# A change to a kernel

A Trainium2 kernel in raw Bass for eight cores. Each change is traced through the code before it is run; then its result is given, and at the end why.

## The inputs

From the reference program:

~~~python
kernel_name = 'mk_recurrent_d1_jaxref_1024_4e6351'
~~~

The reference program's inputs, by name, type and shape, before any split over the cores:

~~~text
L0_attn_x: float32 [2, 8192, 1024]
L0_attn_Wq: float32 [1024, 1024]
L0_attn_bq: float32 [1024]
L0_attn_Wk: float32 [1024, 1024]
L0_attn_bk: float32 [1024]
L0_attn_Wv: float32 [1024, 1024]
L0_attn_bv: float32 [1024]
L0_attn_Wo: float32 [1024, 1024]
L0_attn_bo: float32 [1024]
L0_ffn_W_fc: float32 [4096, 1024]
L0_ffn_ln_w: float32 [4096]
L0_ffn_ln_b: float32 [4096]
L0_ffn_W_proj: float32 [1024, 4096]
~~~

## The kernel

This version passes the check below. Parts that the changes do not touch are left out, as marked.

~~~python
import numpy as np
from contextlib import ExitStack
import ml_dtypes
import concourse.bass as bass
import concourse.mybir as mybir
F32 = mybir.dt.float32
BF16 = mybir.dt.bfloat16
AF = mybir.ActivationFunctionType
ALU = mybir.AluOpType
AXX = mybir.AxisListType.X
D = 1024
HP = 8
FF = 4096
HCN = FF // 128
SEQ = 8192
NG = SEQ // 512
OWN = SEQ // 4
LN_EPS = 1e-5
ABS_EPS = 1e-6
def build():
# ... lines 21 to 36 left out
    tabk = inp("tabk", [NG, 128, 4096], BF16)
# ... lines 38 to 47 left out
    def sb(name, shape, dt=F32):
        return es.enter_context(nc.sbuf_tensor(name, shape, dt))
    S = nc.alloc_semaphore
    identb = sb("identb", [128, 128], BF16)
    ones_f = sb("ones_f", [128, 128])
    epscol = sb("epscol", [128, 1])
    ones_b = sb("ones_b", [128, 128], BF16)
# ... lines 55 to 68 left out
    pb = [es.enter_context(nc.psum_tensor(f"pb{i}", [128, 512], F32)) for i in range(4)]
    esA = ExitStack()
    sbA = lambda name, shape, dt=F32: esA.enter_context(nc.sbuf_tensor(name, shape, dt))
    ind_s = sbA("ind_s", [128, 1024], BF16)
    sq = [sbA(f"sq{i}", [128, 1024], BF16) for i in range(2)]
    kr = [sbA(f"kr{i}", [128, 1024], BF16) for i in range(2)]
    kab = [sbA(f"kab{i}", [128, 1024], BF16) for i in range(2)]
    Vst = [sbA(f"Vst{i}", [128, 8 * 4 * 192], BF16) for i in range(2)]
    Wv_sb = sbA("Wv_sb", [128, 8 * D], BF16)
    xnT = [sbA(f"xnT{i}", [128, 8 * 512], BF16) for i in range(2)]
    Wq_sb = sbA("Wq_sb", [128, 8 * D], BF16)
    xo = [sbA(f"xo{i}", [128, 8 * 512], BF16) for i in range(2)]
    xt = sbA("xt", [128, 4 * D])
    Wk_sb = sbA("Wk_sb", [128, 8 * D], BF16)
    gt = [sbA(f"gt{i}", [128, D]) for i in range(2)]
    xnb = [sbA(f"xnb{i}", [128, D], BF16) for i in range(2)]
    gjunk = sbA("gjunk", [128, D], BF16)
# ... lines 86 to 91 stand in the diff
    rst = [sbA(f"rst{i}", [128, 4]) for i in range(2)]
    esA.close()
    esW = ExitStack()
    acc1 = esW.enter_context(nc.sbuf_tensor("acc1", [128, D], F32))
    acc0 = esW.enter_context(nc.sbuf_tensor("acc0", [128, D], F32))
    zb = [esW.enter_context(nc.sbuf_tensor(f"zb{i}", [128, D], F32)) for i in range(3)]
    wo_sb = esW.enter_context(nc.sbuf_tensor("wo_sb", [128, 8 * D], BF16))
    esB = ExitStack()
# ... lines 100 to 111 left out
    cx = [sbB(f"cx{i}", [128, 512]) for i in range(2)]
    ey = [sbB(f"ey{i}", [128, 512]) for i in range(2)]
    esB.close()
    esD = ExitStack()
    sbD = lambda name, shape, dt=F32: esD.enter_context(nc.sbuf_tensor(name, shape, dt))
    wpp = sbD("wpp", [128, HCN * D], BF16)
    hT = [sbD(f"hT{i}", [128, HCN * 256], BF16) for i in range(2)]
    t1 = [sbD(f"t1{i}", [128, 512]) for i in range(2)]
# ... lines 120 to 126 stand in the diff
    negmu = sbD("negmu", [128, 16])
    varc = sbD("varc", [128, 16])
    rstdc = sbD("rstdc", [128, 16])
    bob = sbD("bob", [128, D])
    esD.close()
    esW.close()
    s_const = S("const_by_gpsimd")
    q_const = S("q_const")
    q_c0 = S("q_const_of_projections")
# ... lines 136 to 146 left out
    s_xo = S("own_xnT_kept")
    q_xn = S("q_xn")
    q_tab = [S("q_tab0"), S("q_tab1")]
    s_k = S("qk_projected")
    s_kev = S("qk_copied")
    s_m = S("rope_products")
    s_rope = S("rotated")
    s_sq = S("squared")
# ... lines 155 to 161 stand in the diff
    q_g = [S("q_g0"), S("q_g1")]
    s_gabs = S("gabs_summed")
    s_gd = S("gamma_dve")
    s_gp = S("gamma_pe")
    s_bd = S("bound_dve")
    s_bp = S("bound_pe")
    s_ba = S("bound_act")
    q_kv = [S(f"q_kv{i}") for i in range(4)]
# ... lines 170 to 174 left out
    s_ue = S("unit_copied")
# ... lines 176 to 193 left out
    s_hqa = S("h2_summed")
    s_hr = S("h_sums_folded")
# ... lines 196 to 198 left out
    s_sd = S("h_stats_dve")
# ... lines 200 to 207 left out
    KU = lambda g, p: 4 * g + 4 * (g // 4) + p
# ... lines 209 to 212 left out
    G0 = [0]
    for q, s in UNITS:
        G0.append(G0[-1] + NST[s])
    NSTEP = G0[-1]
# ... lines 217 to 221 left out
    STEPS = [(u, q, s, parts) for u, (q, s) in enumerate(UNITS) for parts in parts_of(s)]
# ... lines 223 to 228 left out
    for G in range(NSTEP):
        u, k = STEPS[G][0], G - G0[STEPS[G][0]]
        at = G + 2 if u == 0 else max(G + 2, G0[u] + 4 + k // 2)
        AV1[at].append(G)
        AV2[at + 1].append(G)
    NB = 4 * HCN
# ... lines 235 to 237 left out
    for G in range(NSTEP):
        k, n = G - G0[STEPS[G][0]], FILL[-1]
        if G < hold or k < 2 or 4 <= k < 7 or len(STEPS[G][3]) == 2:
            more = 0
        elif k < 4:
            more = 2 * k - 2
        else:
            more = 2 if n % 16 < 8 or n % 8 in (0, 3, 6) else 1
        more = min(more, 8 - n % 8, 8 * (NB + 1) - n)
        FILL.append(n + more)
        if more and (n + more) % 8 == 0:
# ... lines 249 to 255 left out
    for u in range(31):
        at = max(at, G0[u + 1] + 2)
# ... lines 258 to 262 left out
    for G in range(NSTEP):
# ... lines 264 to 267 left out
        if not todo:
# ... lines 269 to 271 left out
            elif np_ < HCN and np_ < nf:
# ... lines 273 to 277 left out
        PREP[G] = todo.pop(0)
        if not todo:
            ends.append(G)
    assert len(ORDER) == 64 and not todo
    TILE_AT = [ORDER.index(j) for j in range(64)]
    FREE_AT = {G0[4 * q + 3] + min(16 * r + 15, NST[3] - 1): (q + 1, r) for q in range(7) for r in range(4)}
    tr_ps = [psS[0][:, 0:512].bitcast(BF16), psS[0][:, 512:1024].bitcast(BF16)]
# ... lines 285 to 294 stand in the diff
        e.wait_ge(s_ind, NU)
        e.wait_ge(s_vev, 8 * NG)
        e.wait_ge(s_xo, NG)
        e.wait_ge(s_gabs, 64)
# ... lines 299 to 306 stand in the diff
    def attn_over(e):
        e.wait_ge(s_pv, NSTEP)
        e.wait_ge(s_nr, 12 * 32)
    def ffn1_over(e):
        e.wait_ge(s_f, 4 * HCN)
        e.wait_ge(s_zc, 4 * HCN)
        for i in range(4):
# ... lines 314 to 318 left out
    def sync_program(e):
# ... lines 320 to 324 left out
        def load_tab(t):
            s, r = divmod(t, 5)
            if t >= 2:
                e.wait_ge(s_rope, 4 * (t - 1))
            src = tabq[s] if r == 4 else tabk[4 * s + r]
            e.dma_start(out=tab[t % 2][:], in_=src).then_inc(q_tab[t % 2], 16)
        def store_k(g, p):
# ... lines 332 to 338 stand in the diff
                        in_=Vst[g % 2][:].rearrange("p (q c v) -> p q c v", q=8, c=4)).then_inc(q_vo[g % 2], 16)
        for sub in range(4):
            load_x(0, sub)
        e.dma_start(out=bkc[:], in_=bk_c).then_inc(q_c0, 16)
        e.dma_start(out=bqc[:], in_=bq_c).then_inc(q_c0, 16)
        load_tab(0)
        e.dma_start(out=ind_s[:], in_=ind_i).then_inc(q_c0, 16)
        for sub in range(4):
            load_x(1, sub)
        load_tab(1)
        for g in range(NG):
            t = g + g // 4
            store_k(g, 0)
            if g + 2 < NG:
# ... lines 353 to 355 left out
            if g + 2 < NG:
# ... lines 357 to 362 left out
            if g == NG - 1:
# ... lines 364 to 377 left out
                        in_=K_dram[q, :, 2048 * r:2048 * (r + 1)]).then_inc(q_kv[r], 16)
            e.dma_start(out=Vsb[:, 16 * 192 * r:16 * 192 * (r + 1)],
                        in_=V_dram[q, :, 16 * 192 * r:16 * 192 * (r + 1)]).then_inc(q_kv[r], 16)
        e.wait_ge(s_xn, 4 * NG)
        e.wait_ge(s_tr, 4 * NG)
        e.wait_ge(s_k, KU(NG - 1, 3) + 1)
        e.wait_ge(s_gabs, 64)
# ... lines 385 to 392 stand in the diff
        for tt in range(4):
            e.dma_start(out=xn5[:, 4096 * tt:4096 * (tt + 1)], in_=xn_dram[tt]).then_inc(q_xt, 16)
        for G in range(NSTEP):
            for n in BLOCKS_AT.get(G, []):
                hc, tt = divmod(n, 4)
                e.wait_ge(s_zc, n + 1)
                e.dma_start(out=z_dram[hc, :, tt * 512:(tt + 1) * 512], in_=zst[n % 4][:]).then_inc(q_z[n % 4], 16)
# ... lines 400 to 422 left out
    def gpsimd_program(e):
# ... lines 424 to 435 left out
        e.memset(ones_f[:], 1.0)
        e.memset(ones_b[:], 1.0)
# ... lines 438 to 445 left out
        for g in range(NG):
            s, k = divmod(g, 4)
# ... lines 448 to 451 left out
            e.tensor_copy(out=xo[s % 2][:].rearrange("p (f t) -> p f t", f=8)[:, :, 128 * k:128 * (k + 1)],
                          in_=xnT[g % 2][:].rearrange("p (f t) -> p f t", f=8)[:, :, 0:128]).then_inc(s_xo, 1)
# ... lines 454 to 481 left out
        def load_z(k):
            b, i = divmod(k, 8)
# ... lines 484 to 492 left out
    def tensor_program(e):
        e.wait_ge(s_const, 2)
        def transpose_x(g, sub):
# ... lines 496 to 499 left out
            for fc in range(8):
                tr = e.transpose(tr_ps[w % 2][:, fc * 128:(fc + 1) * 128], xnb[w % 2][:, fc * 128:(fc + 1) * 128],
                                 identb[:])
            tr.then_inc(s_tr, 1)
        def project_k(g, p):
            u = KU(g, p)
            if p == 0:
                e.wait_ge(s_xev, 4 * (g + 1))
            if g == 0:
                e.wait_ge(q_wk[p], 16)
            if u:
                e.wait_ge(s_kev, 2 * (u - 1) if p == 0 and g % 4 == 0 else 2 * u)
            for ab, bank in ((0, kA), (1, kB)):
                for fc in range(8):
                    c = fc * D + 256 * p + 128 * ab
                    mm = e.matmul(bank, Wk_sb[:, c:c + 128], xnT[g % 2][:, fc * 512:(fc + 1) * 512],
                                  start=(fc == 0), stop=(fc == 7))
            mm.then_inc(s_k, 1)
        def project_q(s, p):
            u = QU(s, p)
            banks = (kA, kB) if p % 2 == 0 else (v0[:], v1[:])
            if p == 0:
                e.wait_ge(s_xo, 4 * (s + 1))
                e.wait_ge(q_wq, 16)
                e.wait_ge(s_kev, 2 * u)
            elif p == 1:
                e.wait_ge(s_vev, 8 * (4 * s + 4) if s < 3 else 8 * (NG - 1))
            else:
                e.wait_ge(s_kev, 2 * (u - 1))
            for ab in range(2):
                for fc in range(8):
                    c = fc * D + 256 * p + 128 * ab
                    mm = e.matmul(banks[ab], Wq_sb[:, c:c + 128], xo[s % 2][:, fc * 512:(fc + 1) * 512],
                                  start=(fc == 0), stop=(fc == 7))
            mm.then_inc(s_k, 1)
        def project_v(g, sub):
# ... lines 536 to 550 stand in the diff
        def norms(u, p, bank):
            e.wait_ge(s_sq, u + 1)
            e.matmul(bank[:], ind_s[:, 128 * p:128 * (p + 1)], sq[u % 2][:, 0:512], start=(p == 0), stop=False)
            e.matmul(bank[:], ind_s[:, 512 + 128 * p:512 + 128 * (p + 1)], sq[u % 2][:, 512:1024],
# ... lines 555 to 568 stand in the diff
            if p == 1:
# ... lines 570 to 577 stand in the diff
        for g in range(2, NG - 1):
            project_k(g, 0)
            if g % 4 == 0:
                norms(QU(g // 4 - 1, 2), 2, qu)
# ... lines 582 to 598 stand in the diff
                s = g // 4
                project_q(s, 0)
                norms(KU(g, 3), 3, ku)
                project_q(s, 1)
                project_q(s, 2)
                if s:
                    e.wait_ge(s_uq, 2 * s)
                norms(QU(s, 0), 0, qu)
# ... lines 607 to 620 stand in the diff
        project_q(3, 3)
        norms(QU(3, 1), 1, qu)
        project_v(g, 0)
        norms(QU(3, 2), 2, qu)
        project_v(g, 1)
        norms(QU(3, 3), 3, qu)
        project_v(g, 2)
        e.wait_ge(s_bd, 2)
        e.matmul(pb[2][:, 0:16], ones_f[0:16, :], udiag[:], start=True, stop=True).then_inc(s_bp, 1)
        e.wait_ge(s_gd, 1)
        e.matmul(pb[3][:, 0:2], ones_f[:], gs2[:], start=True, stop=True).then_inc(s_gp, 1)
        project_v(g, 3)
        e.wait_ge(s_xev, 4 * NG)
        e.wait_ge(s_kev, 2 * NU)
        def scores(G):
# ... lines 636 to 641 stand in the diff
            qc = q * OWN + s * 512
            for kc, a, o in parts:
                w = 512 - 128 * a
                e.matmul(b[:, o:o + w], Ksb[0:64, 128 * kc:128 * (kc + 1)], Q_sb[0:64, qc + 128 * a:qc + 512],
                         start=True, stop=True)
                mm = e.matmul(b[:, 512 + o:512 + o + w], Ksb[64:128, 128 * kc:128 * (kc + 1)],
                              Q_sb[64:128, qc + 128 * a:qc + 512], start=True, stop=True, tile_position=(64, 0))
            mm.then_inc(s_S, 1)
        def weigh(H, kind, second):
            u, q, s, parts = STEPS[H]
            if not second:
                if H == 0:
                    e.wait_ge(s_vev, 8 * NG)
# ... lines 655 to 658 left out
                if H == G0[u] and u:
                    e.wait_ge(s_ue, u)
            P = Pb[H % 5]
            first = H == G0[u] and not second
            for n, (kc, a, o) in enumerate(parts):
                last = H == G0[u + 1] - 1 and second and n == len(parts) - 1
# ... lines 665 to 668 left out
                if kind == 0:
                    e.matmul(oA, wA[0:64], pA[0:64], start=first, stop=last)
                    mm = e.matmul(oB, wB[64:128], pB[64:128], start=first, stop=last, tile_position=(64, 0))
                else:
                    e.matmul(oB, wB[0:64], pB[0:64], start=first, stop=last)
                    mm = e.matmul(oA, wA[64:128], pA[64:128], start=first, stop=last, tile_position=(64, 0))
            mm.then_inc(s_pv if second else s_r1, 1)
        def ffn_low(n, fc):
            hc, tt = divmod(n, 4)
            if fc == 0:
# ... lines 679 to 687 left out
            mm = e.matmul(fps[n % 2][:], wfc[hc % 3][0:64, fc * 128:(fc + 1) * 128],
                          xn5[0:64, tt * 4096 + fc * 512:tt * 4096 + (fc + 1) * 512], start=(fc == 0), stop=False)
            if fc == 7:
                mm.then_inc(s_fl, 1)
        def ffn_high(n, fc):
            hc, tt = divmod(n, 4)
            if fc == 0:
                e.wait_ge(s_fl, n + 1)
            mm = e.matmul(fps[n % 2][:], wfc[hc % 3][64:128, fc * 128:(fc + 1) * 128],
                          xn5[64:128, tt * 4096 + fc * 512:tt * 4096 + (fc + 1) * 512], start=False, stop=(fc == 7),
                          tile_position=(64, 0))
            if fc == 7:
                mm.then_inc(s_f, 1)
        def ffn_slot(k):
            m, fc = divmod(k, 8)
            if m < NB:
                ffn_low(m, fc)
            if m:
                ffn_high(m - 1, fc)
        def c_row(i):
# ... lines 708 to 713 left out
            e.matmul(fps[i % 2][:], ones_f[:], a[:, 512 * (i % 2):512 * (i % 2) + 512],
                     start=True, stop=True).then_inc(s_cp, 1)
        for G in range(NSTEP + 4):
# ... lines 717 to 720 left out
            elif AV1[G] + AV2[G] and AV2[G - 1]:
# ... lines 722 to 732 left out
        def out_proj(k):
            tc, half = divmod(k, 2)
            if k == 0:
                e.wait_ge(q_wo, 16)
            if k % 8 == 0:
                e.wait_ge(s_nr, 12 * (28 + tc // 4 + 1))
            if k >= 2:
                e.wait_ge(s_o, 4 * (k - 2) + 2)
            for cc in range(8):
                mm = e.matmul(wop[half], Q_sb[:, cc * OWN + tc * 128:cc * OWN + (tc + 1) * 128],
                              wo_sb[:, cc * D + half * 512:cc * D + (half + 1) * 512],
                              start=(cc == 0), stop=(cc == 7))
            mm.then_inc(s_wo, 1)
        def ffn_out(k, groups):
            tc, half = divmod(k, 2)
            b = tc // 2
            if groups[0] == 0:
                if k == 0:
                    e.wait_ge(q_w2, 16 * 8)
                if k < 2:
                    e.wait_ge(s_cc, k + 3)
                if k >= 4:
                    e.wait_ge(s_t, 2 * (k - 4) + 1)
            for i in groups:
                if k % 4 == 0:
                    e.wait_ge(s_gelu, 8 * b + i + 1)
                for hc in range(4 * i, 4 * i + 4):
                    c = hc * 256 + (tc % 2) * 128
                    mm = e.matmul(ops[k % 4], hT[b % 2][:, c:c + 128],
                                  wpp[:, hc * D + half * 512:hc * D + (half + 1) * 512],
                                  start=(hc == 0), stop=(hc == HCN - 1))
# ... lines 764 to 819 stand in the diff
            e.wait_ge(s_mv, 4 * (g + 1))
            if g:
                e.wait_ge(s_rst, g)
            if g >= 2:
                e.wait_ge(s_xn, 4 * (g - 1))
            e.activation(out=lnv[:], in_=mv[g % 2][:].rearrange("p (s k) -> p s k", k=2)[:, :, 1], func=AF.Ln,
                         bias=epscol[:]).then_inc(s_lnv, 1)
            e.wait_ge(s_lnv, g + 1)
            e.activation(out=rst[g % 2][:], in_=lnv[:], func=AF.Exp, scale=-0.5).then_inc(s_rst, 1)
        def copy_x(g, sub):
            w = 4 * g + sub
            e.wait_ge(s_tr, w + 1)
            if sub == 0 and g >= 2:
                e.wait_ge(s_xo, g - 1)
            e.copy(out=xnT[g % 2][:].rearrange("p (f t) -> p f t", f=8)[:, :, sub * 128:(sub + 1) * 128],
                   in_=tr_ps[w % 2].rearrange("p (f t) -> p f t", f=8)).then_inc(s_xev, 1)
        def copy_qk(u, p, banks, bias):
            e.wait_ge(s_k, u + 1)
            if u >= 2:
                e.wait_ge(s_m, u - 1)
            for ab in range(2):
                e.activation(out=kab[u % 2][:, 512 * ab:512 * (ab + 1)], in_=banks[ab], func=AF.Identity,
                             bias=bias[:, 2 * p + ab:2 * p + ab + 1]).then_inc(s_kev, 1)
        def copy_v(g, sub):
            v = 4 * g + sub
# ... lines 845 to 854 stand in the diff
                e.wait_ge(s_gabs, j)
            e.activation(out=gjunk[:], in_=gt[j % 2][:], func=AF.Abs, accum_out=gsum[:, j:j + 1]).then_inc(s_gabs, 1)
        rstd(0)
        for sub in range(4):
            copy_x(0, sub)
        e.wait_ge(q_c0, 16 * 3)
        e.wait_ge(s_const, 3)
        copy_qk(KU(0, 0), 0, (kA, kB), bkc)
        rstd(1)
        for p in range(1, 4):
            copy_qk(KU(0, p), p, (kA, kB), bkc)
        for sub in range(4):
# ... lines 867 to 876 stand in the diff
        for g in range(2, NG - 1):
            js = list(GABS[g])
            copy_qk(KU(g, 0), 0, (kA, kB), bkc)
            rstd(g + 1)
# ... lines 881 to 896 stand in the diff
            if g % 4 == 3:
                for p in range(4):
                    copy_qk(QU(g // 4, p), p, (kA, kB) if p % 2 == 0 else (v0[:], v1[:]), bqc)
        g = NG - 1
        for p in range(4):
            copy_qk(KU(g, p), p, (kA, kB), bkc)
        for p in range(4):
            copy_qk(QU(3, p), p, (kA, kB) if p % 2 == 0 else (v0[:], v1[:]), bqc)
        for sub in range(3):
            copy_v(g, sub)
# ... lines 907 to 910 left out
        copy_v(NG - 1, 3)
        e.wait_ge(s_tr, 4 * NG)
# ... lines 913 to 915 left out
        for G in range(NSTEP):
# ... lines 917 to 922 left out
        def gelu(k):
            b, i = divmod(k, 8)
            h = hT[b % 2][:, 1024 * i:1024 * (i + 1)]
            e.wait_ge(q_zb[k % 3], 16 * (k // 3 + 1))
            if i == 0 and b >= 2:
                e.wait_ge(s_pj, 4 * (b - 1))
                e.wait_ge(s_ha, 8 * (b - 1))
            e.activation(out=h, in_=zb[k % 3][:], func=AF.Gelu).then_inc(s_gelu, 1)
            if k == 0:
                e.wait_ge(s_pv, NSTEP)
            if k >= 2:
                e.wait_ge(s_hqa, k - 1)
            e.wait_ge(s_gelu, k + 1)
            e.activation(out=hsq[k % 2][:], in_=h, func=AF.Square).then_inc(s_hsq, 1)
        def rstd_h(b):
            e.wait_ge(s_sd, 4 * (b + 1))
            e.activation(out=varc[:, 2 * b:2 * b + 2], in_=varc[:, 2 * b:2 * b + 2], func=AF.Ln,
                         bias=epscol[:]).then_inc(s_sa, 1)
            e.wait_ge(s_sa, 2 * b + 1)
            e.activation(out=rstdc[:, 2 * b:2 * b + 2], in_=varc[:, 2 * b:2 * b + 2], func=AF.Exp,
                         scale=-0.5).then_inc(s_sa, 1)
        def gate(k):
            tc, half = divmod(k, 2)
            e.wait_ge(s_t, 2 * k + 2)
            if half == 0 and tc >= 2:
                e.wait_ge(q_y[tc % 2], 16 * (tc // 2))
            e.activation(out=out[tc % 2][:, 512 * half:512 * (half + 1)], in_=t1[k % 2][:], func=AF.Tanh,
                         scale=0.5).then_inc(s_si, 1)
        for k in range(8):
# ... lines 952 to 972 stand in the diff
            for sub in range(4):
                w = 4 * g + sub
                e.wait_ge(q_x[sub], 16 * (g + 1))
                if w >= 4:
                    e.wait_ge(s_mv, w - 3)
                for hf in range(2):
                    e.bn_stats(out=bst[:, 12 * sub + 6 * hf:12 * sub + 6 * hf + 6],
                               in_=xt[:, sub * D + 512 * hf:sub * D + 512 * (hf + 1)]).then_inc(s_bst, 1)
            for sub in range(4):
                w = 4 * g + sub
                e.wait_ge(s_bst, 2 * w + 2)
                if sub == 0 and g >= 2:
                    e.wait_ge(s_rst, g - 1)
                e.bn_aggr(out=mv[g % 2][:, 2 * sub:2 * sub + 2],
                          in_=bst[:, 12 * sub:12 * sub + 12]).then_inc(s_mv, 1)
# ... lines 988 to 994 left out
        def rotate(u, p, t, dst):
            k = kab[u % 2]
            tp = tab[t % 2][:, 1024 * p:1024 * (p + 1)]
            if p == 0:
                e.wait_ge(q_tab[t % 2], 16 * (t // 2 + 1))
            e.wait_ge(s_kev, 2 * u + 2)
            if u:
                e.wait_ge(s_rope, u)
            e.tensor_mul(pa[:].rearrange("p (k t) -> p k t", k=2),
                         k[:, 0:512].rearrange("p (k t) -> p k t", k=1).broadcast_to([128, 2, 512]),
                         tp.rearrange("p (k t) -> p k t", k=2))
            e.tensor_mul(pbb[:, 0:512], k[:, 512:1024], tp[:, 512:1024])
            e.tensor_mul(pbb[:, 512:1024], k[:, 512:1024], tp[:, 0:512]).then_inc(s_m, 1)
            e.wait_ge(s_m, u + 1)
            e.tensor_sub(dst, pa[:].rearrange("p (k t) -> p k t", k=2),
                         pbb[:].rearrange("p (k t) -> p k t", k=2)).then_inc(s_rope, 1)
            e.wait_ge(s_rope, u + 1)
            if u >= 2:
                e.wait_ge(s_ind, u - 1)
# ... lines 1014 to 1022 stand in the diff
        def max_k(g):
            e.wait_ge(s_ind, KU(g, 3) + 1)
            e.reduce_max(uacc[:, 2:3], ku[0:16, :], axis=AXX).then_inc(s_uk, 1)
            e.wait_ge(s_uk, 2 * g + 1)
            e.tensor_max(uacc[:, 0:1], uacc[:, 0:1], uacc[:, 2:3]).then_inc(s_uk, 1)
        def max_q(s):
            e.wait_ge(s_ind, QU(s, 3) + 1)
# ... lines 1030 to 1032 left out
        stats(0)
        for sub in range(4):
            normalise(0, sub)
        stats(1)
# ... lines 1037 to 1044 left out
        stats(2)
# ... lines 1046 to 1054 left out
        for g in range(2, NG):
            more = g + 1 < NG
            if more:
                stats(g + 1)
# ... lines 1059 to 1063 left out
            if more:
# ... lines 1065 to 1067 left out
            if more:
# ... lines 1069 to 1079 left out
        e.wait_ge(s_uk, 2 * NG)
# ... lines 1081 to 1087 left out
        e.reduce_max(bias8[:], pb[2][:, 0:16].rearrange("p (q h) -> p q h", h=2), axis=AXX).then_inc(s_bd, 1)
        e.wait_ge(s_gp, 1)
        e.tensor_scalar(out=thr[:, 0:2], in0=pb[3][:, 0:2], scalar1=0.5 / (D * FF), scalar2=0.5 * ABS_EPS,
# ... lines 1091 to 1096 left out
        def ternary(n, i):
# ... lines 1098 to 1106 left out
            elif i == 1:
                e.tensor_scalar(out=tb[:], in0=wfb[b][:], scalar1=thr[:, 2 + w:3 + w], scalar2=None,
                                op0=ALU.is_lt).then_inc(s_tn, 1)
            elif i == 2 and w == 0:
# ... lines 1111 to 1114 left out
            elif i == 2:
                e.wait_ge(s_tn, c + 2)
                e.tensor_sub(ta[:], ta[:], tb[:]).then_inc(s_tn, 1)
            elif i == 3:
# ... lines 1119 to 1124 left out
            elif i == 4:
# ... lines 1126 to 1131 left out
        def unit_copy(u):
            e.wait_ge(s_pv, G0[u + 1])
# ... lines 1134 to 1136 left out
            e.tensor_copy(out=ey[u % 2][:], in_=cB[:]).then_inc(s_ue, 1)
        def unit_end(u, i):
            q, s = UNITS[u]
            x, y, r = cx[u % 2], ey[u % 2], rs[u % 2]
            k, step = divmod(i - 2, 3)
            c = slice(128 * k, 128 * (k + 1))
            qc = q * OWN + s * 512 + 128 * k
            if i == 0:
                e.wait_ge(s_ue, u + 1)
                e.tensor_copy(out=r[0:64, :], in_=x[64:128, :])
                e.tensor_copy(out=r[64:128, :], in_=y[0:64, :]).then_inc(s_sh, 1)
            elif i == 1:
                e.wait_ge(s_sh, 2 * u + 1)
                e.tensor_copy(out=x[64:128, :], in_=y[64:128, :]).then_inc(s_sh, 1)
            elif step == 0:
                e.wait_ge(s_sh, 2 * u + 2)
                e.reciprocal(out=r[:, c], in_=r[:, c]).then_inc(s_nr, 1)
            elif step == 1:
# ... lines 1155 to 1159 left out
        def ffn_copy(n):
            e.wait_ge(s_f, n + 1)
            if n >= 4:
                e.wait_ge(q_z[n % 4], 16 * (n // 4))
            e.tensor_copy(out=zst[n % 4][:], in_=fps[n % 2][:]).then_inc(s_zc, 1)
        def c_copy(i):
            a = (acc1, acc0)[i // 2]
            e.wait_ge(s_cp, i + 1)
# ... lines 1168 to 1174 stand in the diff
            if u and G == G0[u] + 1:
                unit_copy(u - 1)
            if DIAG[G]:
                kc, a, o = parts[-1]
                i, np2 = parts[0][0] % 4, len(parts)
                e.wait_ge(s_ex, G + 1)
                P = Pb[G % 5][:].rearrange("p (h t) -> p h t", h=2)
                if np2 == 1:
                    P = P[:, :, 0:128]
                    m = masks[:, 128 * i:128 * (i + 1)].rearrange("p (h t) -> p h t", h=1).broadcast_to([128, 2, 128])
                elif a == 3:
# ... lines 1186 to 1203 left out
        def add_h(k):
            b, i = divmod(k, 8)
            h = hT[b % 2][:, 1024 * i:1024 * (i + 1)]
            e.wait_ge(s_gelu, k + 1)
            if i == 0:
                if b:
                    e.wait_ge(s_hr, 2 * b)
                e.tensor_copy(out=hs[:], in_=h).then_inc(s_ha, 1)
            else:
                e.wait_ge(s_ha, k)
                e.tensor_add(hs[:], hs[:], h).then_inc(s_ha, 1)
        def fold(b):
            e.wait_ge(s_ha, 8 * (b + 1))
            if b:
# ... lines 1218 to 1233 stand in the diff
            c = slice(512 * half, 512 * (half + 1))
            t = t1[k % 2]
            e.wait_ge(s_pj, k + 1)
            if k % 4 == 0:
                e.wait_ge(s_sa, 2 * (tc // 2 + 1))
            if k >= 2:
                e.wait_ge(s_o, 4 * (k - 1))
            e.scalar_tensor_tensor(out=t[:], in0=acc1[:, c], scalar=negmu[:, tc:tc + 1], in1=ops[k % 4],
                                   op0=ALU.mult, op1=ALU.add).then_inc(s_t, 1)
            e.wait_ge(s_t, 2 * k + 1)
            e.scalar_tensor_tensor(out=t[:], in0=t[:], scalar=rstdc[:, tc:tc + 1], in1=acc0[:, c],
                                   op0=ALU.mult, op1=ALU.add).then_inc(s_t, 1)
        def gate_out(k):
            tc, half = divmod(k, 2)
            c = slice(512 * half, 512 * (half + 1))
            o, t = out[tc % 2], t1[k % 2]
            e.wait_ge(s_si, k + 1)
            e.scalar_tensor_tensor(out=o[:, c], in0=o[:, c], scalar=1.0, in1=t[:],
                                   op0=ALU.add, op1=ALU.mult).then_inc(s_o, 1)
            e.wait_ge(s_wo, k + 1)
            e.wait_ge(s_o, 4 * k + 1)
            e.tensor_add(t[:], wop[half], bob[:, c]).then_inc(s_o, 1)
            e.wait_ge(s_o, 4 * k + 2)
            e.tensor_mul(o[:, c], o[:, c], t[:]).then_inc(s_o, 1)
            if half == 0:
                e.wait_ge(q_f[tc % 2], 16 * (tc // 2 + 1))
            e.wait_ge(s_o, 4 * k + 3)
            e.scalar_tensor_tensor(out=o[:, c], in0=o[:, c], scalar=0.5, in1=xf[tc % 2][:, c],
                                   op0=ALU.mult, op1=ALU.add).then_inc(s_o, 1)
        for k in range(8):
            add_h(k)
        fold(0)
# ... lines 1266 to 1288 stand in the diff
        block.sync(sync_program)
        block.tensor(tensor_program)
        block.scalar(scalar_program)
        block.vector(vector_program)
        block.gpsimd(gpsimd_program)
    es.close()
    return nc
BF = ml_dtypes.bfloat16
def kv_rows(m):
    rows = []
    for g in range(NG):
# ... lines 1300 to 1302 left out
def own_rows(m):
    return np.concatenate([np.arange((4 * g + m) * 128, (4 * g + m + 1) * 128) for g in range(NG)])
# ... lines 1305 to 1307 left out
def rope_tables(pos):
    i = np.arange(D // 2, dtype=np.float32)
    fc = np.power(np.float32(10000.0), -2.0 * i / np.float32(D)).astype(np.float32)
    n = len(pos) // 512
    ang = pos.astype(np.float32)[None, :] * fc[:, None]
    cs = np.stack([np.cos(ang), np.sin(ang)], axis=0).reshape(2, 4, 128, n, 512)
    return np.ascontiguousarray(cs.transpose(3, 2, 1, 0, 4)).reshape(n, 128, 4096).astype(BF)
def prep_core(inp, c):
    b, m = divmod(c, 4)
# ... lines 1317 to 1353 left out
def kernel(**inputs):
# ... lines 1355 to 1357 left out
    res = run_bass_kernel_spmd(nc, in_maps, core_ids=list(range(8)))
    out = np.zeros((2, SEQ, D), np.float32)
    for c in range(8):
        b, m = divmod(c, 4)
        out[b][own_rows(m)] = res.results[c]["y"]
    return out
~~~

## The check

Each version is built for the chip and then run in the instruction-level simulator with its race detector on. The run must end, and the outputs must be finite and agree with the reference within bounds. A version can fail by a data race, a semaphore race, a deadlock, NaN or inf, wrong values, a read of memory that it has not written, or a refusal by the build. The simulator fills memory that was never written with NaN and refuses most reads of bytes that still belong to an earlier tile. The race detector takes semaphore waits and drains, with what follows from them, as order. Queue order serves between TensorE's matmuls and transposes, except in the row-tile case below; on another engine it does not order a compute instruction's write after an earlier compute instruction's read, whatever the distance. It also counts as data races, when nothing orders them, two engines on one PSUM bank and 32-partition quadrant, reads included; two matmuls from different row tiles of one tiling mode into one bank and quadrant; and two Pool instructions in which different Q7 cores both read or both write the same 16 partitions, the cores being counted from each operand's start partition. A wait on an engine's compute instruction covers its earlier compute instructions. Most reads of SBUF or PSUM bytes last written under another tensor's name are refused, padding included.

## Change 1, to the kernel above

~~~diff
--- before.py
+++ after.py
@@ -86,6 +86,7 @@
     pa = sbA("pa", [128, 1024], BF16)
     pbb = sbA("pbb", [128, 1024], BF16)
     tab = [sbA(f"tab{i}", [128, 4096], BF16) for i in range(2)]
+    kr += [sbA(f"kr{i}", [128, 1024], BF16) for i in (2, 3)]
     bst = sbA("bst", [128, 4 * 2 * 6])
     mv = [sbA(f"mv{i}", [128, 8]) for i in range(2)]
     lnv = sbA("lnv", [128, 4])
@@ -120,7 +121,7 @@
     hsq = [sbD(f"hsq{i}", [128, D], BF16) for i in range(2)]
     hs = sbD("hs", [128, D])
     hs1 = sbD("hs1", [128, 256])
-    hq1 = sbD("hq1", [128, 512])
+    hq1 = sbD("hq1", [128, 256])
     xf = [sbD(f"xf{i}", [128, D]) for i in range(2)]
     out = [sbD(f"out{i}", [128, D]) for i in range(2)]
     meanc = sbD("meanc", [128, 16])
@@ -155,7 +156,7 @@
     s_ind = S("norms_summed")
     s_uk = S("k_norms_maxed")
     s_uq = S("q_norms_maxed")
-    q_ko = [S("q_ko0"), S("q_ko1")]
+    q_ko = [S(f"q_ko{i}") for i in range(4)]
     s_v = S("v_projected")
     s_vev = S("v_copied")
     q_vo = [S("q_vo0"), S("q_vo1")]
@@ -285,10 +286,13 @@
     kA, kB = psS[1][:, 0:512], psS[1][:, 512:1024]
     v0, v1 = pb[0], pb[1]
     ku, qu = pb[2], pb[3]
+    def v_banks(g, sub):
+        return (kA, kB) if g == NG - 1 and sub % 2 else (v0[:], v1[:])
     cA, cB = pb[0], pb[1]
     fps = [pb[2], pb[3]]
     ops = [pb[2][:], pb[3][:], psS[0][:, 0:512], psS[0][:, 512:1024]]
-    stp, sqp = pb[0], pb[1][:, 0:512]
+    sqp = [pb[0][:, 0:256], pb[1][:, 0:256]]
+    stp = [pb[0][:, 256:260], pb[1][:, 256:260]]
     wop = [psS[1][:, 0:512], psS[1][:, 512:1024]]
     GABS = [range(0)] * 2 + [range(5 * (g - 2), min(5 * (g - 1), 64)) for g in range(2, NG)]
     def proj_over(e):
@@ -299,8 +303,8 @@
         e.wait_ge(s_uk, 2 * NG)
         e.wait_ge(s_bd, 4)
         e.wait_ge(s_gd, 3)
-        e.wait_ge(q_ko[0], 16 * 32)
-        e.wait_ge(q_ko[1], 16 * 32)
+        for i in range(4):
+            e.wait_ge(q_ko[i], 16 * NG)
         e.wait_ge(q_vo[0], 16 * 8)
         e.wait_ge(q_vo[1], 16 * 8)
         e.wait_ge(q_xn, 16 * 4)
@@ -332,7 +336,7 @@
             n = 4 * g + p
             e.wait_ge(s_rope, KU(g, p) + 1)
             e.dma_start(out=K_dram.rearrange("(r f) p c -> f p r c", f=4)[p][:, :, g * 512:(g + 1) * 512],
-                        in_=kr[n % 2][:].rearrange("p (r c) -> p r c", r=2)).then_inc(q_ko[n % 2], 16)
+                        in_=kr[n % 4][:].rearrange("p (r c) -> p r c", r=2)).then_inc(q_ko[n % 4], 16)
         def store_v(g):
             e.wait_ge(s_vev, 8 * (g + 1))
             e.dma_start(out=V_dram.rearrange("q p (c v) -> p q c v", v=192)[:, :, 4 * g:4 * g + 4, :],
@@ -385,8 +389,9 @@
         for r in range(4):
             if r == 3:
                 store_v(NG - 1)
+            for i in range(4):
+                e.wait_ge(q_ko[i], 16 * 4 * (r + 1))
             for i in range(2):
-                e.wait_ge(q_ko[i], 16 * 8 * (r + 1))
                 e.wait_ge(q_vo[i], 16 * 2 * (r + 1))
             load_kv(0, r)
         proj_over(e)
@@ -536,15 +541,17 @@
             v = 4 * g + sub
             if v == 0:
                 e.wait_ge(q_wv, 16)
-            if v:
+            if g == NG - 1:
+                e.wait_ge(s_vev, 2 * (v - 1) if sub else 2 * v)
+            elif v:
                 e.wait_ge(s_vev, 2 * v)
             if sub == 0 and g and g % 4 == 0:
                 e.wait_ge(s_kev, 2 * (QU(g // 4 - 1, 3) + 1))
             if sub == 0 and g == NG - 1:
                 e.wait_ge(s_kev, 2 * (QU(3, 3) + 1))
             for fc in range(8):
-                for half, bank in ((0, v0), (1, v1)):
-                    mm = e.matmul(bank[:], xnT[g % 2][:, fc * 512 + sub * 128:fc * 512 + (sub + 1) * 128],
+                for half, bank in enumerate(v_banks(g, sub)):
+                    mm = e.matmul(bank, xnT[g % 2][:, fc * 512 + sub * 128:fc * 512 + (sub + 1) * 128],
                                   Wv_sb[:, fc * D + 512 * half:fc * D + 512 * (half + 1)],
                                   start=(fc == 0), stop=(fc == 7))
             mm.then_inc(s_v, 1)
@@ -555,14 +562,16 @@
                      start=False, stop=(p == 3)).then_inc(s_ind, 1)
         for sub in range(4):
             transpose_x(0, sub)
-        for p in range(4):
-            project_k(0, p)
-            if p == 1:
-                e.wait_ge(q_c0, 16 * 3)
-            if p:
-                norms(KU(0, p - 1), p - 1, ku)
+        project_k(0, 0)
+        project_k(0, 1)
+        project_k(0, 2)
+        e.wait_ge(q_c0, 16 * 3)
+        norms(KU(0, 0), 0, ku)
+        project_k(0, 3)
+        norms(KU(0, 1), 1, ku)
         for sub in range(4):
             transpose_x(1, sub)
+        norms(KU(0, 2), 2, ku)
         norms(KU(0, 3), 3, ku)
         for p in range(4):
             project_k(1, p)
@@ -570,8 +579,7 @@
                 e.wait_ge(s_uk, 2)
             if p:
                 norms(KU(1, p - 1), p - 1, ku)
-        for sub in range(4):
-            project_v(0, sub)
+            project_v(0, p)
         for sub in range(4):
             transpose_x(2, sub)
             project_v(1, sub)
@@ -582,17 +590,17 @@
             project_v(g, 0)
             norms(*((QU(g // 4 - 1, 3), 3, qu) if g % 4 == 0 else (KU(g - 1, 3), 3, ku)))
             project_k(g, 1)
+            project_v(g, 1)
             transpose_x(g + 1, 0)
-            project_v(g, 1)
             e.wait_ge(s_uk, 2 * g)
             norms(KU(g, 0), 0, ku)
+            project_k(g, 2)
             transpose_x(g + 1, 1)
-            project_k(g, 2)
             norms(KU(g, 1), 1, ku)
+            project_v(g, 2)
             transpose_x(g + 1, 2)
-            project_v(g, 2)
+            project_k(g, 3)
             transpose_x(g + 1, 3)
-            project_k(g, 3)
             norms(KU(g, 2), 2, ku)
             project_v(g, 3)
             if g % 4 == 3:
@@ -607,14 +615,18 @@
                 project_q(s, 3)
                 norms(QU(s, 1), 1, qu)
         g = NG - 1
-        for p in range(4):
-            project_k(g, p)
-            if p == 1:
-                e.wait_ge(s_uk, 2 * g)
-            norms(*((KU(g, p - 1), p - 1, ku) if p else (KU(g - 1, 3), 3, ku)))
+        project_k(g, 0)
+        norms(KU(g - 1, 3), 3, ku)
+        project_k(g, 1)
+        project_k(g, 2)
+        e.wait_ge(s_uk, 2 * g)
+        norms(KU(g, 0), 0, ku)
+        project_k(g, 3)
+        norms(KU(g, 1), 1, ku)
         project_q(3, 0)
+        norms(KU(g, 2), 2, ku)
+        project_q(3, 1)
         norms(KU(g, 3), 3, ku)
-        project_q(3, 1)
         project_q(3, 2)
         e.wait_ge(s_uq, 6)
         norms(QU(3, 0), 0, qu)
@@ -636,6 +648,8 @@
             u, q, s, parts = STEPS[G]
             if G >= 2:
                 e.wait_ge(s_ex, G - 1)
+            if G == 1:
+                e.wait_ge(s_vev, 8 * NG)
             if parts[0][0] == 16 * s:
                 e.wait_ge(q_kv[s], 32 * (q + 1))
             b = psS[G % 2]
@@ -764,56 +778,60 @@
             if groups[-1] == 7:
                 mm.then_inc(s_pj, 1)
         def sum_squares(k):
-            i = k % 8
+            b, i = divmod(k, 8)
             e.wait_ge(s_hsq, k + 1)
             if k == 0:
                 e.wait_ge(s_ue, 32)
-            elif i == 0:
-                e.wait_ge(s_hr, 2 * (k // 8))
-            e.matmul(sqp, ones_b[:], hsq[k % 2][:, 0:512], start=(i == 0), stop=False)
-            e.matmul(sqp, ones_b[:], hsq[k % 2][:, 512:1024], start=False, stop=(i == 7)).then_inc(s_hqa, 1)
+            elif i == 0 and b >= 2:
+                e.wait_ge(s_sd, 4 * (b - 1))
+            for j in range(4):
+                mm = e.matmul(sqp[b % 2], ones_b[:], hsq[k % 2][:, 256 * j:256 * (j + 1)],
+                              start=(i == 0 and j == 0), stop=(i == 7 and j == 3))
+            mm.then_inc(s_hqa, 1)
         def stats(b):
             e.wait_ge(s_hr, 2 * (b + 1))
-            if b == 0:
-                e.wait_ge(s_ue, 32)
-            else:
-                e.wait_ge(s_sd, 4 * b)
             for t in range(2):
-                c = 2 * b + t
-                e.matmul(stp[:, c:c + 1], hs1[:, 128 * t:128 * (t + 1)], ones_f[:, 0:1], start=True, stop=True)
-                e.matmul(stp[:, 16 + c:17 + c], hq1[:, 128 * t:128 * (t + 1)], ones_f[:, 0:1],
-                         start=True, stop=False)
-                mm = e.matmul(stp[:, 16 + c:17 + c], hq1[:, 256 + 128 * t:256 + 128 * (t + 1)], ones_f[:, 0:1],
-                              start=False, stop=True)
+                e.matmul(stp[b % 2][:, t:t + 1], hs1[:, 128 * t:128 * (t + 1)], ones_f[:, 0:1], start=True, stop=True)
+                mm = e.matmul(stp[b % 2][:, 2 + t:3 + t], hq1[:, 128 * t:128 * (t + 1)], ones_f[:, 0:1],
+                              start=True, stop=True)
             mm.then_inc(s_st, 1)
         out_proj(0)
         out_proj(1)
         for i in range(8):
             for k in range(4):
                 ffn_out(k, [i])
-            for k in ([0], [1], [2, 3], [4, 5], [6, 7], [], [], [])[i]:
-                sum_squares(k)
             if i == 6:
                 stats(0)
-                sum_squares(8)
-                sum_squares(9)
-        sum_squares(10)
-        sum_squares(11)
-        out_proj(2)
-        sum_squares(12)
-        sum_squares(13)
-        out_proj(3)
+            for k in ([0], [1], [2, 3], [4, 5], [6, 7], [8], [9, 10], [11, 12, 13])[i]:
+                sum_squares(k)
+        ffn_out(4, list(range(8)))
         sum_squares(14)
         sum_squares(15)
-        for b in range(1, 8):
-            for i in range(4):
-                ffn_out(4 * b + i, list(range(8)))
-                if i == 1:
-                    stats(b)
-                out_proj(4 * b + i)
-                if b + 1 < 8:
-                    sum_squares(8 * b + 8 + 2 * i)
-                    sum_squares(8 * b + 9 + 2 * i)
+        out_proj(2)
+        ffn_out(5, list(range(8)))
+        out_proj(3)
+        stats(1)
+        out_proj(4)
+        sum_squares(16)
+        sum_squares(17)
+        ffn_out(6, list(range(8)))
+        out_proj(5)
+        for k in (18, 19, 20):
+            sum_squares(k)
+        ffn_out(7, list(range(8)))
+        out_proj(6)
+        for k in (21, 22, 23):
+            sum_squares(k)
+        for k in range(8, 32):
+            b, i = divmod(k, 4)
+            ffn_out(k, list(range(8)))
+            out_proj(k - 1)
+            if i == 0:
+                stats(b)
+            if b + 1 < 8:
+                sum_squares(8 * b + 8 + 2 * i)
+                sum_squares(8 * b + 9 + 2 * i)
+        out_proj(31)
     def scalar_program(e):
         e.wait_ge(s_const, 2)
         def rstd(g):
@@ -845,10 +863,10 @@
             e.wait_ge(s_v, v + 1)
             if sub == 0 and g >= 2:
                 e.wait_ge(q_vo[g % 2], 16 * (g // 2))
-            for half, bank in ((0, v0), (1, v1)):
+            for half, bank in enumerate(v_banks(g, sub)):
                 dst = Vst[g % 2][:].rearrange("p (q c k d) -> p q c k d", q=8, c=4, k=3)
                 e.copy(out=dst[:, 4 * half:4 * half + 4, sub, 0:3:2, :],
-                       in_=bank[:].rearrange("p (q k d) -> p q k d", q=4, k=2)).then_inc(s_vev, 1)
+                       in_=bank.rearrange("p (q k d) -> p q k d", q=4, k=2)).then_inc(s_vev, 1)
         def gabs(j):
             e.wait_ge(q_g[j % 2], 16 * (j // 2 + 1))
             if j:
@@ -867,10 +885,10 @@
             copy_x(1, sub)
         copy_qk(KU(1, 0), 0, (kA, kB), bkc)
         rstd(2)
+        copy_v(0, 0)
         for p in range(1, 4):
             copy_qk(KU(1, p), p, (kA, kB), bkc)
-        for sub in range(4):
-            copy_v(0, sub)
+            copy_v(0, p)
         for sub in range(4):
             copy_x(2, sub)
             copy_v(1, sub)
@@ -881,16 +899,16 @@
             copy_v(g, 0)
             gabs(js[0])
             copy_qk(KU(g, 1), 1, (kA, kB), bkc)
+            copy_v(g, 1)
             copy_x(g + 1, 0)
-            copy_v(g, 1)
-            copy_x(g + 1, 1)
             gabs(js[1])
             copy_qk(KU(g, 2), 2, (kA, kB), bkc)
+            copy_x(g + 1, 1)
+            copy_v(g, 2)
             copy_x(g + 1, 2)
-            copy_v(g, 2)
-            copy_x(g + 1, 3)
             gabs(js[2])
             copy_qk(KU(g, 3), 3, (kA, kB), bkc)
+            copy_x(g + 1, 3)
             copy_v(g, 3)
             for j in js[3:]:
                 gabs(j)
@@ -952,21 +970,16 @@
             gelu(k)
         e.wait_ge(s_nr, 12 * 32)
         for b in range(8):
-            more = b + 1 < 8
-            if more:
-                for k in range(8, 12):
-                    gelu(8 * b + k)
+            head = 5 if b == 0 else 2 if b < 7 else 0
+            for k in range(head):
+                gelu(8 * b + 8 + k)
             rstd_h(b)
-            gate(4 * b)
-            if more:
-                gelu(8 * b + 12)
-                gelu(8 * b + 13)
-            gate(4 * b + 1)
-            if more:
-                gelu(8 * b + 14)
-                gelu(8 * b + 15)
-            gate(4 * b + 2)
-            gate(4 * b + 3)
+            for i in range(4):
+                if b < 7:
+                    for k in range(2 * i + 2, 2 * i + 4):
+                        if head <= k < 8:
+                            gelu(8 * b + 8 + k)
+                gate(4 * b + i)
     def vector_program(e):
         e.wait_ge(s_const, 2)
         def stats(g):
@@ -1014,9 +1027,9 @@
             e.tensor_mul(sq[u % 2][:].rearrange("p (k t) -> p k t", k=2), dst, dst).then_inc(s_sq, 1)
         def rotate_k(g, p):
             n = 4 * g + p
-            if n >= 2:
-                e.wait_ge(q_ko[n % 2], 16 * (n // 2))
-            rotate(KU(g, p), p, g + g // 4, kr[n % 2][:].rearrange("p (k t) -> p k t", k=2))
+            if n >= 4:
+                e.wait_ge(q_ko[n % 4], 16 * (n // 4))
+            rotate(KU(g, p), p, g + g // 4, kr[n % 4][:].rearrange("p (k t) -> p k t", k=2))
         def rotate_q(s, p):
             rotate(QU(s, p), p, 5 * s + 4,
                    Q_sb[:].rearrange("p (k f t) -> p f k t", k=2, f=4)[:, p, :, s * 512:(s + 1) * 512])
@@ -1168,7 +1181,7 @@
             e.tensor_copy(out=a[:, 512 * (i % 2):512 * (i % 2) + 512], in_=fps[i % 2][:]).then_inc(s_cc, 1)
         for G in range(NSTEP):
             u, q, s, parts = STEPS[G]
-            if G == G0[1]:
+            if G == 26:
                 proj_over(e)
             for n in BLOCKS_AT.get(G, []):
                 ffn_copy(n)
@@ -1218,16 +1231,16 @@
                 e.wait_ge(s_st, b)
             e.reduce_sum(hs1[:], hs[:].rearrange("p (c t) -> p t c", c=4), axis=AXX).then_inc(s_hr, 1)
             e.wait_ge(s_hqa, 8 * (b + 1))
-            e.tensor_copy(out=hq1[:], in_=sqp).then_inc(s_hr, 1)
+            e.tensor_copy(out=hq1[:], in_=sqp[b % 2]).then_inc(s_hr, 1)
         def h_stats(b):
             c = slice(2 * b, 2 * b + 2)
             e.wait_ge(s_st, b + 1)
-            e.tensor_scalar_mul(meanc[:, c], stp[:, 2 * b:2 * b + 2], 1.0 / FF).then_inc(s_sd, 1)
+            e.tensor_scalar_mul(meanc[:, c], stp[b % 2][:, 0:2], 1.0 / FF).then_inc(s_sd, 1)
             e.wait_ge(s_sd, 4 * b + 1)
             e.tensor_scalar_mul(negmu[:, c], meanc[:, c], -1.0).then_inc(s_sd, 1)
             e.tensor_mul(meanc[:, c], meanc[:, c], meanc[:, c]).then_inc(s_sd, 1)
             e.wait_ge(s_sd, 4 * b + 3)
-            e.scalar_tensor_tensor(out=varc[:, c], in0=stp[:, 16 + 2 * b:18 + 2 * b], scalar=1.0 / (128 * FF),
+            e.scalar_tensor_tensor(out=varc[:, c], in0=stp[b % 2][:, 2:4], scalar=1.0 / (128 * FF),
                                    in1=meanc[:, c], op0=ALU.mult, op1=ALU.subtract).then_inc(s_sd, 1)
         def gate_in(k):
             tc, half = divmod(k, 2)
@@ -1266,23 +1279,18 @@
         for b in range(8):
             more = b + 1 < 8
             if more:
-                for k in range(8, 12):
-                    add_h(8 * b + k)
+                add_h(8 * b + 8)
+                add_h(8 * b + 9)
             h_stats(b)
             gate_in(4 * b)
-            gate_out(4 * b)
-            if more:
-                add_h(8 * b + 12)
-                add_h(8 * b + 13)
-            gate_in(4 * b + 1)
-            gate_out(4 * b + 1)
-            if more:
-                add_h(8 * b + 14)
-                add_h(8 * b + 15)
-            gate_in(4 * b + 2)
-            gate_out(4 * b + 2)
-            gate_in(4 * b + 3)
-            gate_out(4 * b + 3)
+            for i in range(4):
+                if i < 3:
+                    if more:
+                        add_h(8 * b + 10 + 2 * i)
+                    gate_in(4 * b + i + 1)
+                    if more:
+                        add_h(8 * b + 11 + 2 * i)
+                gate_out(4 * b + i)
             if more:
                 fold(b + 1)
     with nc.Block() as block:
~~~

### Trace

1. Hunks in order:
 - `kr` gains slots 2 and 3 after `tab`: 4096 bytes per partition; `bst`, `mv`, `lnv`, `rst` move up.
 - `hq1` shrinks to 256 columns.
 - `q_ko` becomes four semaphores.
 - `v_banks` sends odd subs of group 15 to `kA, kB`. `sqp`, `stp` become pairs inside `pb[0]`, `pb[1]`.
 - `proj_over`, `store_k` and the sync waits use the four semaphores.
 - `project_v` gets new waits.
 - PE prologue, group loop and group 15 are reordered. `scores(1)` gains an `s_vev` wait.
 - `sum_squares`, `stats` and the FFN tail are rewritten.
 - ACT `copy_v`, group order and gelu/gate order follow.
 - DVE: `rotate_k` slots, `proj_over` moved from `G0[1]` to 26, `fold`, `h_stats` and the gate order.

2. Could a `kr` slot be overwritten during its store? n = 4g+p, so slot = p. For n=4, `rotate_k` waits `q_ko[0]` ≥ 16; n=63 waits `q_ko[3]` ≥ 16·15. The sync engine issues store n only after the rotation, so each semaphore has one DMA in flight. After all groups each holds 16·16, as `proj_over` asks. For r=0 the sync wait is 64, covering groups 0 to 3, the 2048 columns loaded. The DVE's own read of slot p, in the squaring of unit u−4 or older, is finished: rotation u−1 waited `s_ind` ≥ u−2, and that norm waited `s_sq`. Closed.

3. Does the extra 4 KiB fit? The printed phase-A tensors total about 176,400 bytes; `Q_sb`, as its indexing implies, adds 32,768, and the constants about 1 KiB, near 210,300 of the 212,992 that the Trainium skill's SBUF page leaves after the scratch. The masks and small columns are in left-out lines, so the byte total cannot be completed. Nothing printed exceeds the limit.

4. `v_banks` at g=15. Sub 0 (v=60) waits `s_vev` 120 and every q copy; `v0, v1` are free. Sub 1 waits 120 and uses `kA, kB`, whose last copy the same `s_kev` wait covers. Sub 2 waits 122, so copy 60 is out of `v0, v1`. Sub 3 waits 124, so copy 61 is out of `kA, kB`. Can `scores(1)`, which writes `psS[1]`, meet ACT reading `kA`? `if G == 1` waits 8·16 = 128, every V copy. `scores(0)` writes `psS[0]`. Closed.

5. Prologue: can a deferred norm starve the DVE? Rotation u=2 needs `s_ind` 1 and u=3 needs 2; `norms(KU(0,0))` and `norms(KU(0,1))` both precede the transposes of group 1. Beside its load, behind `q_wk[3]`, `project_k(0,3)` needs only the copy of unit 2, which waits `s_m` 1. `norms(KU(0,2))` follows the transposes, and its next user is rotation 4, which itself needs those transposes. In group 1, PE alternates k and v as ACT does: copies k0, v0, k1, v1. No cycle.

6. Middle group. PE: k1, v1, t0, norm 0, k2, t1, norm 1, v2, t2, k3, t3, norm 2, v3. ACT: k1, v1, x0, k2, x1, v2, x2, k3, x3, v3. Each PE projection waits for a copy earlier in ACT's list. Copy k2 waits for the products of rotation (g,0), which needs only copy k0. On PE `xnT[(g+1)%2]` was last read by group g−1, ahead of t0, and `copy_x` waits `s_tr`, and `s_xo` for GpSimd's copy out of that buffer, so the overwrite is ordered. In group 15, k3 needs copy k2, after rotation 0; norms 0 and 1 precede what rotations 2 and 3 ask for. Closed.

7. New squares layout: h has four 256-token blocks per 1024 columns. `sum_squares` adds j=0..3 into one 256-column range, with start only at i=0, j=0. The old 512-column sum folded in halves gives the same total. The Trainium skill's PSUM page says a starting matmul clears bits across its bank and quadrants, so could `stats` break an open group? `stats(b)` writes bank b%2 after `s_hr` 2(b+1), when that bank's squares are complete and copied; the open group b+1 is in the other bank.

8. Bank reuse: block 2 starts in `pb[0]` at k=16 and waits `s_sd` 4, all of `h_stats(0)`; block 3 waits 8. `fold(b)` read its bank before `stats(b)` passed `s_hr`. First use waits `s_ue` 32, and `pb[1]` comes later on the same queue. `fold` waits `s_st` b before rewriting `hs1`, `hq1`. No engine meets PE in these banks.

9. FFN opening as a deadlock test. At i=7 PE asks for squares 11, 12, 13. ACT reaches gelu 12 before `rstd_h(0)`; its square needs `s_hqa` 11, given by square 10 at i=6. Gelu 13 follows gate 0, which needs `gate_in(0)` and so `s_pj` 1, issued by `ffn_out(0,[7])` before those squares. `stats(0)` comes at i=6. `ffn_out(4)` needs gelu 15, whose predecessor Square 14 needs `s_hqa` 13, supplied by square 12. It proceeds.

10. Later trips: `out_proj(3)` needs `s_o` 6, from `gate_out(1)`. `stats(1)` needs fold 1 after `gate_out(3)`, which needs `s_wo` 4, already issued. Squares 18 to 20 need gate 4 and `s_pj` 5: done. `out_proj(6)` needs `gate_out(4)`, preceded on DVE by `gate_in(5)` with `s_pj` 6. At k=8, `out_proj(7)` needs `s_o` 22, then frees `gate_out(7)`, fold 2 and `stats(2)`. At k=12 the pattern repeats; at k=28 no squares remain and `out_proj(31)` closes. `gate_in(k+1)` uses the other `t1` slot, and `gate_in(k)` waits `s_o` 4(k−1), so no slot is lost.

11. Is DVE safe without `proj_over` from `G0[1]` to 26? `unit_copy(0)` at `G0[1]+1` writes `cx`/`ey`, phase-B space over phase-A tensors. It waits `s_pv`, behind PE's waits on all `s_kev`, `s_vev` and norms, which also cover the DVE rotations. Late K and V stores are not all covered by the first unit's loads, so an overlap with `kr2`/`kr3` would be unsafe. The placement depends on left-out lines 100 to 111; plausible sizes put `cx`/`ey` near `pa` and `tab`, below the new slots, tenants whose users are finished. No printed line shows an overlap.

12. The riskiest new access is the earlier DVE writing of phase-B space, ordered in print by `e.wait_ge(s_pv, G0[u + 1])`; the unfinished space sum comes next. Bank reuse, semaphore counts and queue orders all close, so a pass is forecast, with a data race as the chief alternative.

Verdict before the run: it passes the check (chance of passing: 69 in 100).

### Result

The version passed the check. It also gave the right result on a Trainium2 chip.

## Why change 1 passed

A near version deadlocked:

~~~text
DeadlockException: Deadlock detected!
simulate(): machine quiescent with 5 timeline(s) still parked — deadlock:
  Core 0: ACT waits for PE, PE waits for ACT.
  Core 0: ACT is stuck at I-23614 (EventSemaphore, just before kernel.py:947): h2_summed (Sem184) is 12 and must be >= 13. PE I-17817 (Matmult, kernel.py:788) would add 1, but comes 23 instructions after I-17794, where PE is stuck; 51 more instructions would add to it.
[cut]
~~~

From that version to this one (the hunks that bear on the fault; one other is left out):

~~~diff
--- before.py
+++ after.py
@@ -801,25 +801,32 @@
             for k in range(4):
                 ffn_out(k, [i])
-            for k in ([0], [1], [2, 3], [4, 5], [6, 7], [], [], [])[i]:
-                sum_squares(k)
             if i == 6:
                 stats(0)
-                sum_squares(8)
-                sum_squares(9)
-        sum_squares(10)
-        sum_squares(11)
-        for k in range(4, 32):
+            for k in ([0], [1], [2, 3], [4, 5], [6, 7], [8], [9, 10], [11, 12, 13])[i]:
+                sum_squares(k)
+        ffn_out(4, list(range(8)))
+        sum_squares(14)
+        sum_squares(15)
+        out_proj(2)
+        ffn_out(5, list(range(8)))
+        out_proj(3)
+        stats(1)
+        out_proj(4)
+        sum_squares(16)
+        sum_squares(17)
+        ffn_out(6, list(range(8)))
+        out_proj(5)
+        for k in (18, 19, 20):
+            sum_squares(k)
+        ffn_out(7, list(range(8)))
+        out_proj(6)
+        for k in (21, 22, 23):
+            sum_squares(k)
+        for k in range(8, 32):
             b, i = divmod(k, 4)
             ffn_out(k, list(range(8)))
+            out_proj(k - 1)
             if i == 0:
                 stats(b)
-            if k < 6:
-                out_proj(k - 2)
-                sum_squares(2 * k + 4)
-                sum_squares(2 * k + 5)
-                if k == 5:
-                    out_proj(4)
-            else:
-                out_proj(k - 1)
             if b + 1 < 8:
                 sum_squares(8 * b + 8 + 2 * i)
~~~

The easiest place to break was the opening of the FFN tail, where PE and ACT feed each other: ACT's Square k waits `e.wait_ge(s_hqa, k - 1)`, and PE's `sum_squares` supplies that count.

In the near version ACT sat at `h2_summed` 12, needing 13, so at Square 14. The missing increment is square 12's. There PE's program order was squares 10 and 11, then `ffn_out(4, ...)`, `stats(1)` because `i == 0` at k=4, `out_proj(2)`, and only then `sum_squares(2 * k + 4)`, which is square 12. But `ffn_out(4)` waits `e.wait_ge(s_gelu, 8 * b + i + 1)`, up to 16, and gelu 15 stands behind Square 14 on ACT. PE was stuck 23 instructions before the matmul that would have added 1. With each wait and each matmul as one instruction, the last group's 4 matmuls of `ffn_out(4)`, 5 instructions of `stats(1)`, 9 of `out_proj(2)` and 5 of square 12 make 23, so PE stood at the `s_gelu` wait for 16.

This version puts squares 11, 12 and 13 in the last entry, `[11, 12, 13]`, before `ffn_out(4, list(range(8)))`. With 12 and 13 summed, `s_hqa` reaches 14, so Square 14 and Square 15 both pass and gelu 15 runs. It also moves `stats(1)` behind `out_proj(3)`, which `gate_out(3)` and so fold 1 need. The deciding rule shows in the message: a semaphore wait holds the instructions behind it on its engine.

The trace in hindsight. The forecast was right. Step 9 decided it: "`ffn_out(4)` needs gelu 15, whose predecessor Square 14 needs `s_hqa` 13, supplied by square 12" is the near version's cycle, closed here. Step 10 closed the `stats(1)` order.

Step 6 says too much with "which needs only copy k0": rotation (g, 0) also waits `q_tab` and `q_ko[0]`, and `s_rope` for the rotation before it. Those hang on earlier rotations and on loads and stores, so no cycle follows.

Steps 3 and 11 rest on left-out lines: the space total and the phase-B overlap. The pass settles that the build has room and that the run reported no race with `proj_over` at 26.

To carry over. When accumulating matmuls are moved in the program of an engine that exchanges waits with another engine, check that each sum the other engine's next wait counts is issued before this engine's own wait on that engine's later output.
